# A change to a kernel

A Trainium2 kernel in Tile for eight cores. Each change is traced through the code before it is run; then its result is given, and at the end why.

## The inputs

From the reference program:

~~~python
kernel_name = 'mk_conv_preact_d1_conv_nchw64_f793cb'
~~~

The reference program's inputs, by name, type and shape, before any split over the cores:

~~~text
x: bfloat16 [8, 64, 224, 224]
L0_conv_W_id: bfloat16 [64, 64, 3, 3]
L0_conv_b_id: bfloat16 [64]
L0_conv_W_dl: bfloat16 [64, 64]
L0_conv_b_dl: bfloat16 [64]
L0_conv_W_al: bfloat16 [64, 64]
L0_conv_b_al: bfloat16 [64]
L0_conv_W1_low: bfloat16 [4, 64]
L0_conv_W2_low: bfloat16 [64, 4]
L0_conv_W_dh: bfloat16 [192, 192]
L0_conv_b_dh: bfloat16 [192]
L0_conv_W_ah: bfloat16 [192, 192]
L0_conv_b_ah: bfloat16 [192]
L0_conv_W1_high: bfloat16 [12, 192]
L0_conv_W2_high: bfloat16 [192, 12]
L0_conv_W_enc: bfloat16 [64, 256, 3, 3]
L0_conv_b_enc: bfloat16 [64]
~~~

## The kernel

This version passes the check below.

~~~python
import numpy as np
import ml_dtypes
import concourse.bass as bass
import concourse.tile as tile
from concourse import mybir
from concourse.libnrt import (
    PhysicalAddress,
    get_dma_mask_from_physical,
    logical_to_physical_core_id,
)
BF = mybir.dt.bfloat16
F32 = mybir.dt.float32
ALU = mybir.AluOpType
ACTF = mybir.ActivationFunctionType
AX = mybir.AxisListType
NC = 8
H = W = 224
C = 64
RS = H // NC
HALF = RS // 2
NK = HALF // 2
GN_N = 2 * H * W
EPS = 1e-5
DEC_LO = [-0.07576571478927333, -0.02963552764599851, 0.49761866763201545, 0.8037387518059161, 0.29785779560527736, -0.09921954357684722, -0.012603967262037833, 0.0322231006040427]
DEC_HI = [-0.0322231006040427, -0.012603967262037833, 0.09921954357684722, 0.29785779560527736, -0.8037387518059161, 0.49761866763201545, 0.02963552764599851, -0.07576571478927333]
MX = [0, 0, 6, 0, 0, 1, 1, 4, 5, 1, 3, 0, 0, 0, 3, 2]
MY = [0, 1, 0, 5, 2, 0, 2, 0, 0, 6, 0, 4, 6, 3, 5, 2]
def input_shard_spec():
    return {}
def _dilate(f, d):
    g = np.zeros((len(f) - 1) * d + 1)
    g[::d] = f
    return g
def _tables():
    base = np.convolve(_dilate(DEC_LO, 1), _dilate(DEC_LO, 2))
    gL = np.convolve(base, _dilate(DEC_LO, 4))
    gH = np.convolve(base, _dilate(DEC_HI, 4))
    n = H
    circ = {}
    for name, g in (("L", gL), ("H", gH)):
        m = np.zeros((n, n))
        for k, v in enumerate(g):
            m[np.arange(n), (np.arange(n) + k) % n] += v
        circ[name] = m
    def basis(u):
        b = np.cos(np.pi * u * (np.arange(n) + 0.5) / n) / np.sqrt(n)
        return b * np.sqrt(2.0) if u != 0 else b
    bs = np.stack([basis(u * 32) for u in range(7)], axis=1)
    proj = np.concatenate([circ["L"].T @ bs, circ["H"].T @ bs], axis=1)
    f = np.zeros((NC, 80, 2, 2, 74))
    for r in range(NC):
        for q in range(40):
            for par in range(2):
                rel = 2 * q + par if q < 39 else -2 + par
                for g in range(2):
                    dst = f[r, 40 * g + q, par, g]
                    for rho in range(30):
                        k = rel + 1 - rho
                        row = RS * r - 1 + rho
                        if 0 <= k < len(gL) and 0 <= row < H:
                            dst[2 * rho] = gL[k]
                            dst[2 * rho + 1] = gH[k]
                    if 0 <= rel < RS:
                        dst[60:74] = proj[RS * r + rel]
    ind = np.zeros((NC, 10, 4, W))
    for r in range(NC):
        for t, row in enumerate((RS * r, RS * r + 5, RS * r + 5, RS * r + RS - 1)):
            for dy in range(3):
                for dx in range(3):
                    for w in range(W):
                        ind[r, dy * 3 + dx, t, w] = 0 <= row + dy - 1 < H and 0 <= w + dx - 1 < W
            ind[r, 9, t, :] = 1
    hm = np.ones((NC, 128, 2))
    hm[0, :, 0] = 0
    hm[NC - 1, :, 1] = 0
    wf = np.zeros((112, 2, 462))
    for h in range(2):
        rows = slice(112 * h, 112 * h + 112)
        wf[:, h, 0:224] = circ["L"].T[rows]
        wf[:, h, 224:448] = circ["H"].T[rows]
        wf[:, h, 448:462] = proj[rows]
    psum = proj.sum(axis=0)
    d8 = (np.outer(psum, psum) / NC).reshape(2, 7, 2, 7).transpose(0, 2, 1, 3).reshape(196)
    dsum = np.array([bs[:, MX[g]].sum() * bs[:, MY[g]].sum() for g in range(16)])
    mask = np.zeros((49, 256))
    cf = np.zeros((128, 420))
    for o in range(256):
        g = o // 4 if o < 64 else (o - 64) // 12
        mask[MX[g] * 7 + MY[g], o] = 1
        if o < 64:
            cf[o, 384] = dsum[g]
        else:
            cf[(o - 64) % 96, 385 + (o - 64) // 96] = dsum[g]
    cf[:, 0:128] = np.kron(np.eye(64), np.ones((2, 2))) / GN_N
    for i in range(2):
        for c in range(64):
            for j in range(2):
                cf[i * 64 + c, 128 + 128 * i + j * 64 + c] = 1
    cf[:, 387] = 1.0
    gains = {"L": gL.sum(), "H": gH.sum()}
    for half, hh in enumerate("LH"):
        for kt, ww in enumerate("LH"):
            cf[64 * half : 64 * half + 64, 388 + kt] = -gains[hh] * gains[ww]
    for p in range(9):
        cf[p, 390 + p] = 1.0
    for p in range(128):
        cf[p, 400 + p % 2] = 1.0
        cf[p, 402 + p % 4] = 1.0
    cg = np.zeros((64, 452))
    cg[:, 0:196] = d8[None, :]
    cg[0:49, 196:452] = mask
    bf = ml_dtypes.bfloat16
    return dict(
        pf=f.reshape(NC, 80, 296).astype(bf),
        pi=ind.reshape(NC, 10, 896).astype(bf),
        hm=hm.astype(np.float32),
        wf=wf.reshape(112, 924).astype(bf),
        cf=cf.astype(np.float32),
        cg=cg.astype(np.float32),
        cb=np.eye(128).astype(bf),
    )
def kernel(tc, ins, outs):
    nc = tc.nc
    P = {k.replace("L0_conv_", ""): v for k, v in ins.items()}
    x = ins["x"]
    out = outs[0]
    T = _tables()
    dram = {k: nc.inline_tensor(v, name="tab_" + k) for k, v in T.items()}
    groups = [list(range(NC))]
    PE = nc.tensor
    V = nc.vector
    S = nc.scalar
    G = nc.gpsimd
    ET = mybir.EngineType
    from contextlib import ExitStack
    with ExitStack() as es:
        es.enter_context(tc.manual_schedule(engines={ET.PE, ET.Activation, ET.DVE, ET.SP}))
        cp = es.enter_context(tc.sbuf_pool(name="cp", bufs=1))
        pA = es.enter_context(tc.psum_pool(name="pA", bufs=2))
        pB = es.enter_context(tc.psum_pool(name="pB", bufs=2))
        pC = es.enter_context(tc.psum_pool(name="pC", bufs=2))
        pid = nc.sync.partition_id()
        X = [cp.tile([128, 30, W], BF, name=f"X{p}") for p in range(4)]
        S1 = cp.tile([112, 2, 74, 64], BF, name="S1")
        bands = cp.tile([128, 30, 2, W], BF, name="bands")
        E = cp.tile([128, NK, 448], BF, name="E")
        cfT = cp.tile([128, 420], F32, name="cfT")
        cgT = cp.tile([64, 452], F32, name="cgT")
        cbT = cp.tile([128, 128], BF, name="cbT")
        pfT = cp.tile([80, 296], BF, name="pfT")
        indT = cp.tile([128, 4, W], BF, name="indT")
        hmT = cp.tile([128, 2], F32, name="hmT")
        wfT = cp.tile([112, 924], BF, name="wfT")
        junk = cp.tile([128, 8, W], BF, name="junk")
        x0s = ExitStack()
        x0p = x0s.enter_context(tc.sbuf_pool(name="x0p", bufs=1))
        x0 = x0p.tile([80, 32, 2, W], BF, name="x0")
        WidN = x0p.tile([64, 576], BF, name="WidN")
        WencN = x0p.tile([64, 2304], BF, name="WencN")
        WalN = cp.tile([64, 64], BF, name="WalN")
        WahN = x0p.tile([96, 2, 192], BF, name="WahN")
        WdlN = cp.tile([64, 64], BF, name="WdlN")
        WdhN = x0p.tile([96, 2, 192], BF, name="WdhN")
        W1lN = cp.tile([4, 64], BF, name="W1lN")
        W1hN = cp.tile([12, 192], BF, name="W1hN")
        W2lN = cp.tile([64, 4], BF, name="W2lN")
        W2hN = cp.tile([96, 2, 12], BF, name="W2hN")
        bvec = cp.tile([128, 8], BF, name="bvec")
        Bt = cp.tile([128, 64], BF, name="Bt")
        wz = x0p.tile([128, 512], BF, name="wz")
        V.memset(wz[:], 0.0)
        V.memset(Bt[:], 0.0)
        V.memset(bvec[:], 0.0)
        V.memset(indT[:], 0.0)
        ident = cbT
        S.dma_start(out=cbT[:], in_=dram["cb"][:, :])
        S.dma_start(out=WdlN[:], in_=P["W_dl"][:, :])
        S.dma_start(out=WdhN[:], in_=P["W_dh"][:, :].rearrange("(k p) c -> p k c", k=2))
        S.dma_start(out=cfT[:], in_=dram["cf"][:, :])
        S.dma_start(out=cgT[:], in_=dram["cg"][:, :])
        xv = x[:, :, :, :].rearrange("b c (r q two) w -> b r q c two w", r=NC, two=2)
        xr = x[:, :, :, :].rearrange("b c (r h) w -> b c r h w", r=NC)
        nb1 = (pid + 1) % NC
        nb2 = (pid + 2) % NC
        nb7 = (pid + 7) % NC
        def load_rows(p, a, b):
            nc.sync.dma_start(
                out=X[p][:, 1 + a : 1 + b, :],
                in_=xr[2 * p : 2 * p + 2, :, bass.ds(pid, 1), a:b].rearrange("b c o h w -> (b c) (o h) w"),
            )
        def load_halo(p):
            nc.sync.dma_start(
                out=X[p][:, 0:1, :],
                in_=xr[2 * p : 2 * p + 2, :, bass.ds(nb7, 1), 27:28].rearrange("b c o h w -> (b c) (o h) w"),
            )
            nc.sync.dma_start(
                out=X[p][:, 29:30, :],
                in_=xr[2 * p : 2 * p + 2, :, bass.ds(nb1, 1), 0:1].rearrange("b c o h w -> (b c) (o h) w"),
            )
        def load_x0(blk, lo, n, q0, c0, c1):
            for g in range(2):
                nc.sync.dma_start(
                    out=x0[40 * g + lo : 40 * g + lo + n, c0:c1, :, :],
                    in_=xv[0, bass.ds(blk, 1), q0 : q0 + n, 32 * g + c0 : 32 * g + c1].rearrange("o q c t w -> (o q) c t w"),
                )
        load_rows(0, 0, 14)
        load_rows(0, 14, 28)
        nc.sync.dma_start(out=pfT[:], in_=dram["pf"][bass.ds(pid, 1), :, :].rearrange("o p e -> (o p) e"))
        load_x0(nb7, 39, 1, 13, 0, 32)
        for c0, c1 in ((0, 9), (9, 21), (21, 32)):
            load_x0(pid, 0, 14, 0, c0, c1)
            load_x0(nb1, 14, 14, 0, c0, c1)
            load_x0(nb2, 28, 11, 0, c0, c1)
        nc.sync.dma_start(out=wfT[:], in_=dram["wf"][:, :])
        nc.sync.dma_start(out=hmT[:], in_=dram["hm"][bass.ds(pid, 1), :, :].rearrange("o p e -> (o p) e"))
        load_halo(0)
        nc.sync.dma_start(out=WencN[:], in_=P["W_enc"][:, :, :, :].rearrange("o c a b -> o (c a b)"))
        nc.sync.dma_start(out=WidN[:], in_=P["W_id"][:, :, :, :].rearrange("o c a b -> o (c a b)"))
        nc.sync.dma_start(out=WalN[:], in_=P["W_al"][:, :])
        nc.sync.dma_start(out=WahN[:], in_=P["W_ah"][:, :].rearrange("(k p) c -> p k c", k=2))
        nc.sync.dma_start(out=indT[0:10], in_=dram["pi"][bass.ds(pid, 1), :, :].rearrange("o p (a b) -> (o p) a b", a=4))
        for p in range(1, 4):
            load_rows(p, 0, 14)
            load_rows(p, 14, 28)
            load_halo(p)
        G.dma_start(out=W1lN[:], in_=P["W1_low"][:, :])
        G.dma_start(out=W1hN[:], in_=P["W1_high"][:, :])
        G.dma_start(out=W2lN[:], in_=P["W2_low"][:, :])
        G.dma_start(out=W2hN[:], in_=P["W2_high"][:, :].rearrange("(k p) c -> p k c", k=2))
        col = lambda nm, a, b: P[nm][a:b].rearrange("(p one) -> p one", one=1)
        G.dma_start(out=bvec[0:64, 1:2], in_=col("b_dl", 0, 64))
        G.dma_start(out=bvec[0:96, 2:3], in_=col("b_dh", 0, 96))
        G.dma_start(out=bvec[0:96, 3:4], in_=col("b_dh", 96, 192))
        G.dma_start(out=bvec[0:64, 0:1], in_=col("b_id", 0, 64))
        G.dma_start(out=bvec[64:128, 0:1], in_=col("b_id", 0, 64))
        G.dma_start(out=bvec[0:64, 4:5], in_=col("b_al", 0, 64))
        G.dma_start(out=bvec[0:96, 5:6], in_=col("b_ah", 0, 96))
        G.dma_start(out=bvec[0:96, 6:7], in_=col("b_ah", 96, 192))
        G.dma_start(out=Bt[9:10, :], in_=P["b_enc"][:].rearrange("(one p) -> one p", one=1))
        Gm = cfT[:, 0:128]
        Rm = [cfT[:, 128:256], cfT[:, 256:384]]
        DCOL = cfT[0:96, 384:387]
        ONE = cfT[:, 387:388]
        NGAIN = cfT[:, 388:390]
        I9 = cfT[0:9, 390:399]
        SEL2 = cfT[:, 400:402]
        SEL4 = cfT[:, 402:406]
        D8 = cgT[:, 0:196]
        MASK = cgT[0:49, 196:452]
        def warm(n):
            for _ in range(n):
                ps = pA.tile([128, 512], F32, name="psWm", tag="a")
                PE.matmul(ps[:], wz[:, 0:128], wz[:], start=True, stop=True)
        W1T = cp.tile([96, 3, 12], BF, name="W1T")
        W2T = cp.tile([12, 3, 96], BF, name="W2T")
        WdT = cp.tile([64, 4, 192], BF, name="WdT")
        Wt = cp.tile([128, 9, 64], BF, name="Wt")
        WencT = x0p.tile([96, 3, 9, 64], BF, name="WencT")
        id2 = cp.tile([128, 64], BF, name="id2")
        bv = cp.tile([128, 8], F32, name="bv")
        bdD = cp.tile([96, 3], F32, name="bdD")
        V.memset(W1T[:], 0.0)
        V.memset(W2T[:], 0.0)
        V.memset(WencT[64:96, 0], 0.0)
        spl = ((0, 5), (5, 9))
        def id_transposes(s):
            t0, t1 = spl[s]
            ps = pA.tile([128, 8, 64], F32, name="psW", tag="a")
            for t in range(t0, t1):
                for hh in range(2):
                    PE.matmul(ps[64 * hh : 64 * hh + 64, t - t0, :], WidN[:, t::9], ident[0:64, 0:64], start=True, stop=True)
            V.tensor_copy(Wt[:, t0:t1], ps[:, 0 : t1 - t0, :])
        def enc_transposes(blk, s):
            k0, kn = ((0, 64), (64, 96), (160, 96))[blk]
            t0, t1 = spl[s]
            ps = pA.tile([128, 8, 64], F32, name="psE", tag="a")
            for t in range(t0, t1):
                PE.matmul(ps[0:kn, t - t0, :], WencN[:, k0 * 9 + t : (k0 + kn) * 9 : 9], ident[0:64, 0:64], start=True, stop=True)
            S.copy(WencT[0:kn, blk, t0:t1], ps[0:kn, 0 : t1 - t0, :])
        def wd_transposes():
            ps = pA.tile([128, 512], F32, name="psM", tag="a")
            PE.matmul(ps[0:64, 0:64], WdlN[:], ident[0:64, 0:64], start=True, stop=True)
            for k in range(2):
                PE.matmul(ps[0:64, 192 + 96 * k : 288 + 96 * k], WdhN[:, k, 0::3], ident[0:96, 0:96], start=True, stop=True)
            V.tensor_copy(WdT[:, 0, 0:64], ps[0:64, 0:64])
            V.tensor_copy(WdT[:, 1, :], ps[0:64, 192:384])
            ps = pA.tile([128, 512], F32, name="psM", tag="a")
            for b in range(1, 3):
                for k in range(2):
                    PE.matmul(ps[0:64, 192 * (b - 1) + 96 * k : 192 * (b - 1) + 96 * k + 96], WdhN[:, k, b::3], ident[0:96, 0:96], start=True, stop=True)
            V.tensor_copy(WdT[:, 2:4, :], ps[0:64, 0:384].rearrange("p (a b) -> p a b", a=2))
        def mlp_transposes():
            ps = pA.tile([128, 512], F32, name="psM", tag="a")
            PE.matmul(ps[0:64, 0:4], W1lN[:], ident[0:4, 0:4], start=True, stop=True)
            for k in range(2):
                PE.matmul(ps[0:96, 12 + 12 * k : 24 + 12 * k], W1hN[:, 96 * k : 96 * k + 96], ident[0:12, 0:12], start=True, stop=True)
            PE.matmul(ps[0:4, 64:128], W2lN[:], ident[0:64, 0:64], start=True, stop=True)
            for k in range(2):
                PE.matmul(ps[0:12, 128 + 96 * k : 224 + 96 * k], W2hN[:, k, :], ident[0:96, 0:96], start=True, stop=True)
            V.tensor_copy(W1T[0:64, 0, 0:4], ps[0:64, 0:4])
            V.tensor_copy(W1T[:, 1:3, :], ps[0:96, 12:36].rearrange("p (a b) -> p a b", a=2))
            V.tensor_copy(W2T[0:4, 0, 0:64], ps[0:4, 64:128])
            V.tensor_copy(W2T[:, 1:3, :], ps[0:12, 128:320].rearrange("p (a b) -> p a b", a=2))
        st = cp.tile([128, 4, 2], F32, name="st")
        sa = cp.tile([128, 4, 2], F32, name="sa")
        bn = cp.tile([128, 4, 14, 6], F32, name="bn")
        mv = cp.tile([128, 4, 3], F32, name="mv")
        def stat_v(p, q):
            V.bn_stats(bn[:, p, q], X[p][:, 1 + 2 * q : 3 + 2 * q, :].rearrange("p a b -> p (a b)"))
        def stat_a(p, na):
            src = X[p][:, 29 - na : 29, :]
            S.activation(junk[:, 0:na], src, ACTF.Square, accum_out=sa[:, p, 1:2])
            S.activation(junk[:, 0:na], src, ACTF.Identity, accum_out=sa[:, p, 0:1])
        def stat_end(p, na):
            nd = RS - na
            V.bn_aggr(mv[:, p, 0:2], bn[:, p, 0 : nd // 2])
            V.scalar_tensor_tensor(mv[:, p, 2:3], mv[:, p, 0:1], mv[:, p, 0:1], mv[:, p, 1:2], ALU.mult, ALU.add)
            if na:
                V.scalar_tensor_tensor(st[:, p, 0:1], mv[:, p, 0:1], float(nd * W), sa[:, p, 0:1], ALU.mult, ALU.add)
                V.scalar_tensor_tensor(st[:, p, 1:2], mv[:, p, 2:3], float(nd * W), sa[:, p, 1:2], ALU.mult, ALU.add)
            else:
                V.tensor_scalar(st[:, p, :], mv[:, p, 0:3:2], float(nd * W), None, ALU.mult)
        def allgather(dst, src):
            with tc.collective(replica_groups=groups, sems=1, shared_outs=[dst]) as cc:
                inc = cc.remote_dma_broadcast_einops(dst, src, remote_sem=cc.sems[0], repeat="R v e -> S (R v) e")
                cc.wait_inc(cc.sems[0], inc, acquire=[dst])
        def exchange(p0, n):
            nv = 2 * n
            ps = pC.tile([128, 512], F32, name="psX", tag="c")
            PE.matmul(ps[0:nv, 0:128], st[:, p0 : p0 + n, :].rearrange("p a b -> p (a b)"), Gm, start=True, stop=True)
            mine = cp.tile([nv, 128], F32, name=f"mine{p0}")
            V.tensor_copy(mine[:], ps[0:nv, 0:128])
            every = cp.tile([8 * nv, 128], F32, name=f"every{p0}")
            allgather(every[:], mine[:])
            return every
        mean = cp.tile([128, 5], F32, name="mean")
        rstd = cp.tile([128, 5], F32, name="rstd")
        sdv = cp.tile([128, 5], F32, name="sdv")
        shift = cp.tile([128, 5], F32, name="shift")
        cbias = cp.tile([128, 2, 4], F32, name="cbias")
        Wc = cp.tile([128, 4, 64], BF, name="Wc")
        edge = cp.tile([128, 4, 4], F32, name="edge")
        dummy = cp.tile([1, 1], F32, name="dummy")
        def affine(ps, cols, n, after=None):
            src = ps[:, 0 : 2 * n].rearrange("p (a b) -> p a b", b=2)
            sc = cp.tile([128, 2, n], F32, name=f"sc{cols.start}")
            dm = mean[:, cols]
            V.tensor_copy(dm, src[:, :, 0])
            V.tensor_tensor(sc[:, 0], dm, dm, ALU.mult)
            V.tensor_tensor(sc[:, 1], src[:, :, 1], sc[:, 0], ALU.subtract)
            V.tensor_scalar(sc[:, 1], sc[:, 1], 0.0, EPS, ALU.max, ALU.add)
            S.activation(sdv[:, cols], sc[:, 1], ACTF.Sqrt)
            if after:
                after()
            V.reciprocal(rstd[:, cols], sdv[:, cols])
            V.scalar_tensor_tensor(shift[:, cols], dm, -1.0, rstd[:, cols], ALU.mult, ALU.mult)
        def fold(p0, n):
            sl = slice(p0, p0 + n)
            ps2 = pC.tile([128, 512], F32, name="psR2", tag="c")
            for i in range(2):
                PE.matmul(ps2[:, 4 * i : 4 * i + n], Rm[i], mean[:, sl], start=True, stop=True)
            V.tensor_scalar(cbias[:, :, sl], ps2[:, 0:8].rearrange("p (a b) -> p a b", a=2)[:, :, 0:n], bv[:, 0:1], None, ALU.add)
            for p in range(p0, p0 + n):
                V.scalar_tensor_tensor(Wc[:, p, :], id2[:], sdv[:, p : p + 1], Wt[:, 4, :], ALU.mult, ALU.add)
        def norm_halo(p):
            for e in range(2):
                V.tensor_tensor(edge[:, p, 2 * e : 2 * e + 1], rstd[:, p : p + 1], hmT[:, e : e + 1], ALU.mult)
                V.tensor_tensor(edge[:, p, 2 * e + 1 : 2 * e + 2], shift[:, p : p + 1], hmT[:, e : e + 1], ALU.mult)
                row = 29 * e
                V.tensor_scalar(X[p][:, row, :], X[p][:, row, :], edge[:, p, 2 * e : 2 * e + 1], edge[:, p, 2 * e + 1 : 2 * e + 2], ALU.mult, ALU.add)
        def norm(p, a, b):
            V.tensor_scalar(X[p][:, a:b, :], X[p][:, a:b, :], rstd[:, p : p + 1], shift[:, p : p + 1], ALU.mult, ALU.add)
        fv = pfT[:].rearrange("p (a b) -> p a b", a=2)
        S1e = [S1[:, h].rearrange("p k (g c) -> p c g k", g=2) for h in range(2)]
        ev = [0]
        def step1(c0, n):
            for h in range(2):
                ps = pB.tile([128, 512], F32, name="ps1", tag=f"b{ev[0] % 2}")
                for ci in range(n):
                    for par in range(2):
                        PE.matmul(
                            ps[0:112, 148 * ci : 148 * ci + 148],
                            x0[:, c0 + ci, par, 112 * h : 112 * h + 112],
                            fv[:, par, :],
                            start=par == 0,
                            stop=par == 1,
                        )
                eng = S.copy if ev[0] % 2 else V.tensor_copy
                eng(S1e[h][:, c0 : c0 + n], ps[0:112, 0 : 148 * n].rearrange("p (c g k) -> p c g k", g=2, k=74))
                ev[0] += 1
        bsh = cp.tile([128, 2, 3], F32, name="bsh")
        scl = cp.tile([128, 3], F32, name="scl")
        def step2(rho):
            ps = pC.tile([128, 512], F32, name="ps2", tag="c")
            for h in range(2):
                PE.matmul(ps[:, 0:448], S1[:, h, 2 * rho : 2 * rho + 2, :].rearrange("p a b -> p (a b)"), wfT[:, 462 * h : 462 * h + 448], start=h == 0, stop=h == 1)
            e = 1 if rho == 0 else 2 if rho == 29 else 0
            for kt in range(2):
                S.activation(bands[:, rho, kt, :], ps[:, 224 * kt : 224 * kt + 224], ACTF.Identity, bias=bsh[:, kt, e : e + 1], scale=scl[:, e : e + 1])
        rng = {0: (slice(1, 224), slice(0, 223)), 1: (slice(0, 224), slice(0, 224)), 2: (slice(0, 223), slice(1, 224))}
        taps = [4, 1, 7, 0, 3, 6, 2, 5, 8]
        Weff = cp.tile([128, 2, 9, 64], BF, name="Weff")
        lk = cp.tile([128, 448], F32, name="lk")
        def enc(k):
            ps = pA.tile([128, 2, W], F32, name="psEn", tag="a")
            for n, (kt, t) in enumerate([(kt, t) for kt in range(2) for t in taps]):
                dy, dx = divmod(t, 3)
                oc, ic = rng[dx]
                for j in range(2):
                    r0 = 14 * j + 2 * k + dy
                    PE.matmul(ps[64 * j : 64 * j + 64, :, oc], Weff[:, kt, t, :], bands[:, r0 : r0 + 2, kt, ic], start=n == 0, stop=False)
            for j in range(2):
                t0 = 0 if (j == 0 and k == 0) else 2 if (j == 1 and k == NK - 1) else 1
                PE.matmul(ps[64 * j : 64 * j + 64], Bt[:], indT[:, t0 : t0 + 2, :], start=False, stop=True)
            pf = ps[:].rearrange("p a b -> p (a b)")
            S.activation(lk[:], pf, ACTF.Copy, scale=0.01)
            V.tensor_tensor(E[:, k, :], pf, lk[:], ALU.max)
        def conv(k, p):
            pt = [pB.tile([128, 512], F32, name=f"pt{i}", tag=f"b{i}") for i in range(2)]
            for n, t in enumerate(taps):
                dy, dx = divmod(t, 3)
                oc, ic = rng[dx]
                for j in range(2):
                    for i in range(2):
                        r0 = 14 * j + 2 * k + dy
                        hs = slice(64 * i, 64 * i + 64)
                        w = Wc[hs, p, :] if t == 4 else Wt[hs, t, :]
                        PE.matmul(
                            pt[i][64 * j : 64 * j + 64, 0:448].rearrange("p (a b) -> p a b", a=2)[:, :, oc],
                            w,
                            X[p][hs, r0 : r0 + 2, ic],
                            start=n == 0,
                            stop=n == 8,
                        )
            return pt
        def evict(k, p, pt, stage, pp):
            for i in range(2):
                V.scalar_tensor_tensor(stage[:, pp, i, :], pt[i][:, 0:448], cbias[:, i, p : p + 1], E[:, k, :], ALU.add, ALU.add)
        warm(10)
        wd_transposes()
        S.activation(dummy[:], wz[0:1, 0:1], ACTF.Sqrt)
        NA = 8
        for q in range(10):
            stat_v(0, q)
        stat_a(0, NA)
        stat_end(0, NA)
        for c0 in (0, 3, 6):
            step1(c0, 3)
        ev0 = exchange(0, 1)
        for c0 in (9, 12, 15, 18):
            step1(c0, 3)
        mlp_transposes()
        V.tensor_copy(bv[:], bvec[:])
        V.tensor_tensor(bdD[:], bv[0:96, 1:4], DCOL, ALU.mult)
        V.tensor_copy(id2[0:64, :], ident[0:64, 0:64])
        V.tensor_copy(id2[64:128, :], ident[64:128, 64:128])
        for c0 in (21, 24):
            step1(c0, 3)
        psd = pC.tile([128, 512], F32, name="psd", tag="c")
        PE.matmul(psd[:, 0:2], ev0[:], SEL2[0:16, :], start=True, stop=True)
        PE.matmul(psd[0:64, 2:4], ev0[:, 0:64], SEL2[0:16, :], start=True, stop=True)
        PE.matmul(psd[64:128, 2:4], ev0[:, 0:64], SEL2[0:16, :], start=True, stop=True)
        src = psd[:, 0:4].rearrange("p (a b) -> p a b", b=2)
        sc = cp.tile([128, 2, 2], F32, name="sc0")
        c5 = slice(0, 5, 4)
        V.tensor_copy(mean[:, c5], src[:, :, 0])
        V.tensor_tensor(sc[:, 0], mean[:, c5], mean[:, c5], ALU.mult)
        V.tensor_tensor(sc[:, 1], src[:, :, 1], sc[:, 0], ALU.subtract)
        V.tensor_scalar(sc[:, 1], sc[:, 1], 0.0, EPS, ALU.max, ALU.add)
        S.activation(sdv[:, c5], sc[:, 1], ACTF.Sqrt)
        step1(27, 3)
        step1(30, 2)
        m0, a0 = mean[:, 4:5], rstd[:, 4:5]
        V.reciprocal(rstd[:, c5], sdv[:, c5])
        WdS = cp.tile([64, 4, 192], BF, name="WdS")
        nm0 = cp.tile([64, 1], F32, name="nm0")
        V.tensor_scalar(WdS[:, 0, 0:64], WdT[:, 0, 0:64], rstd[0:64, 4:5], None, ALU.mult)
        V.tensor_scalar(WdS[:, 1:4, :], WdT[:, 1:4, :], rstd[0:64, 4:5], None, ALU.mult)
        V.tensor_scalar(nm0[:], mean[0:64, 4:5], -1.0, None, ALU.mult)
        S.activation(dummy[:], wz[0:1, 0:1], ACTF.Sigmoid)
        psz = pC.tile([128, 512], F32, name="psz", tag="c")
        psz4 = psz[0:64, 0:196].rearrange("p (h a u v) -> p h a u v", h=2, a=2, u=7)
        for hu in range(2):
            for u in range(7):
                for h in range(2):
                    PE.matmul(
                        psz4[:, hu, :, u, :],
                        S1[:, h, 60 + 7 * hu + u, :],
                        wfT[:, 462 * h + 448 : 462 * h + 462],
                        start=h == 0,
                        stop=h == 1,
                    )
        zg = cp.tile([64, 4, 49], BF, name="zg")
        V.scalar_tensor_tensor(zg[:].rearrange("p a b -> p (a b)"), D8, nm0[:], psz[0:64, 0:196], ALU.mult, ALU.add)
        V.tensor_copy(scl[:, 0:1], a0)
        for e in range(2):
            V.tensor_tensor(scl[:, 1 + e : 2 + e], a0, hmT[:, e : e + 1], ALU.mult)
        for kt in range(2):
            V.tensor_scalar(bsh[:, kt, :], scl[:], m0, NGAIN[:, kt : kt + 1], ALU.mult, ALU.mult)
        enc_transposes(0, 0)
        psp = pA.tile([128, 512], F32, name="psp", tag="a")
        PE.matmul(psp[0:49, 0:64], zg[:, 0, :], WdS[:, 0, 0:64], start=True, stop=True)
        for b in range(3):
            PE.matmul(psp[0:49, 64:256], zg[:, 1 + b, :], WdS[:, 1 + b, :], start=b == 0, stop=b == 2)
        pm = x0p.tile([49, 256], F32, name="pm")
        V.tensor_tensor(pm[:], psp[0:49, 0:256], MASK, ALU.mult)
        step2(0)
        psy = pA.tile([128, 512], F32, name="psy", tag="a")
        PE.matmul(psy[0:1, 0:256], ONE[0:49, :], pm[:], start=True, stop=True)
        ymine = x0p.tile([1, 256], F32, name="ymine")
        V.tensor_copy(ymine[:], psy[0:1, 0:256])
        yall = cp.tile([8, 256], F32, name="yall")
        allgather(yall[:], ymine[:])
        step2(1)
        step2(2)
        step2(3)
        V.scalar_tensor_tensor(shift[:, 0:1], mean[:, 0:1], -1.0, rstd[:, 0:1], ALU.mult, ALU.mult)
        norm_halo(0)
        norm(0, 1, 29)
        id_transposes(0)
        id_transposes(1)
        psq = pC.tile([128, 512], F32, name="psq", tag="c")
        for k, o0 in enumerate((0, 64, 160)):
            PE.matmul(psq[0:96, k : k + 1], yall[:, o0 : o0 + 96], ONE[0:8, :], start=True, stop=True)
        yv = cp.tile([96, 3], BF, name="yv")
        V.tensor_tensor(yv[:], psq[0:96, 0:3], bdD[:], ALU.add)
        step2(14)
        psh = pC.tile([128, 512], F32, name="psh", tag="c")
        PE.matmul(psh[0:12, 0:1], W1T[:, 0, :], yv[:, 0:1], start=True, stop=True)
        for k in range(2):
            PE.matmul(psh[0:12, 1:2], W1T[:, 1 + k, :], yv[:, 1 + k : 2 + k], start=k == 0, stop=k == 1)
        hid = cp.tile([12, 2], BF, name="hid")
        V.tensor_scalar(hid[:], psh[0:12, 0:2], 0.0, None, ALU.max)
        enc_transposes(0, 1)
        pss = pC.tile([128, 512], F32, name="pss", tag="c")
        PE.matmul(pss[0:96, 0:1], W2T[:, 0, :], hid[:, 0:1], start=True, stop=True)
        for k in range(2):
            PE.matmul(pss[0:96, 1 + k : 2 + k], W2T[:, 1 + k, :], hid[:, 1:2], start=True, stop=True)
        sg = cp.tile([96, 3], F32, name="sg")
        S.activation(sg[:], pss[0:96, 0:3], ACTF.Sigmoid)
        S.activation(dummy[:], wz[0:1, 0:1], ACTF.Sqrt)
        for blk in range(1, 3):
            for s in range(2):
                enc_transposes(blk, s)
        sWl = x0p.tile([64, 64], BF, name="sWl")
        sWh = x0p.tile([96, 2, 192], BF, name="sWh")
        sba = x0p.tile([96, 3, 9], BF, name="sba")
        V.tensor_scalar(sWl[:], WalN[:], sg[0:64, 0:1], None, ALU.mult)
        for k in range(2):
            V.tensor_scalar(sWh[:, k], WahN[:, k], sg[:, 1 + k : 2 + k], None, ALU.mult)
        for blk in range(3):
            V.tensor_scalar(sba[:, blk], ONE[0:96, :].to_broadcast([96, 9]), sg[:, blk : blk + 1], bv[0:96, 4 + blk : 5 + blk], ALU.mult, ALU.mult)
        for kt in range(2):
            for s, (t0, t1) in enumerate(spl):
                ps = pA.tile([128, 8, 64], F32, name="psF", tag="a")
                if kt == 0:
                    PE.matmul(ps[0:64, 0 : t1 - t0, :], sWl[:], WencT[0:64, 0, t0:t1, :], start=True, stop=True)
                    hb = ((64, 1),)
                else:
                    hb = ((0, 0), (64, 2))
                for p0, b in hb:
                    for k in range(2):
                        PE.matmul(ps[p0 : p0 + 64, 0 : t1 - t0, :], sWh[:, k, b::3], WencT[:, 1 + k, t0:t1, :], start=k == 0, stop=k == 1)
                (S.copy if s else V.tensor_copy)(Weff[:, kt, t0:t1], ps[:, 0 : t1 - t0, :])
        for rho in (15, 16, 17):
            step2(rho)
        b9 = x0p.tile([9, 9, 64], F32, name="b9")
        for t0, t1 in spl:
            ps9 = pC.tile([128, 8, 64], F32, name="ps9", tag="c")
            for blk in range(3):
                PE.matmul(ps9[0:9, 0 : t1 - t0, :], sba[:, blk, :], WencT[:, blk, t0:t1, :], start=blk == 0, stop=blk == 2)
            V.tensor_tensor(b9[:, t0:t1], ps9[0:9, 0 : t1 - t0, :], I9[:, t0:t1].rearrange("p (a one) -> p a one", one=1).to_broadcast([9, t1 - t0, 64]), ALU.mult)
        with nc.allow_low_precision("bias row"):
            V.tensor_reduce(Bt[0:9, :], b9[:].rearrange("p t o -> p o t"), AX.X, ALU.add)
        x0s.close()
        stg = es.enter_context(tc.sbuf_pool(name="stg", bufs=3))
        lnd = es.enter_context(tc.sbuf_pool(name="lnd", bufs=2))
        ov = out[:, :, :, :].rearrange("b o (r j k) w -> r j o b (k w)", r=NC, j=2)
        nship = [0]
        def ship(k, p0, n, stage):
            nb = 2 * n
            land = lnd.tile([128, 7, 4, 448], BF, name="land")
            inc = sum(
                get_dma_mask_from_physical(logical_to_physical_core_id(r, 0), logical_to_physical_core_id(0, 0)).bit_count()
                for r in range(1, NC)
            )
            with tc.collective(
                replica_groups=groups, sems=1, shared_outs=[land[:]], alternate_barrier_sems=True, stream=f"ship{nship[0] % 2}"
            ) as cc:
                nship[0] += 1
                for arm in tc.SwitchCoreId([ET.Pool, ET.SP], n=128):
                    lg = arm.logical
                    r = lg % NC
                    if r == 0:
                        cc.wait_entry_barrier(synchronizes=[land[:]])
                        cc.wait_inc(cc.sems[0], inc, acquire=[land[:]])
                        for rr in range(NC):
                            for j in range(2):
                                src = (
                                    stage[64 * j : 64 * j + 64, 0:n].rearrange("p a b e -> p (a b) e")
                                    if rr == 0
                                    else land[64 * j : 64 * j + 64, rr - 1, 0:nb]
                                )
                                nc.sync.dma_start(
                                    out=ov[rr, j, :, 2 * p0 : 2 * p0 + nb, 448 * k : 448 * k + 448],
                                    in_=src,
                                )
                    else:
                        tgt = PhysicalAddress.from_phys(logical_to_physical_core_id(lg - r, arm.node_id_4), node_id=arm.node_id_4)
                        mask = get_dma_mask_from_physical(arm.pa.phys, tgt.phys)
                        cc.remote_dma(
                            land[:, r - 1, 0:nb].rearrange("p a e -> p (a e)"),
                            stage[:, 0:n].rearrange("p a b e -> p (a b e)"),
                            remote_sem=cc.sems[0],
                            pid=tgt.pnc,
                            routing_id=tgt.rid,
                            dma_engine_mask=mask,
                        )
        def new_stage():
            return stg.tile([128, 2, 2, 448], BF, name="stage")
        fold(0, 1)
        enc(0)
        pt = conv(0, 0)
        stage = new_stage()
        evict(0, 0, pt, stage, 0)
        ship(0, 0, 1, stage)
        for q in range(10):
            stat_v(1, q)
        stat_a(1, NA)
        stat_end(1, NA)
        ev1 = exchange(1, 1)
        for rho in (4, 5, 18, 19):
            step2(rho)
        for p in (2, 3):
            for q in range(10):
                stat_v(p, q)
            stat_a(p, NA)
            stat_end(p, NA)
        ev2 = exchange(2, 2)
        psr = pC.tile([128, 512], F32, name="psr", tag="c")
        PE.matmul(psr[:, 0:2], ev1[:], SEL2[0:16, :], start=True, stop=True)
        affine(psr, slice(1, 2), 1)
        fold(1, 1)
        norm_halo(1)
        norm(1, 1, 29)
        pt = conv(0, 1)
        stage = new_stage()
        evict(0, 1, pt, stage, 0)
        ship(0, 1, 1, stage)
        enc(1)
        psr = pC.tile([128, 512], F32, name="psr", tag="c")
        PE.matmul(psr[:, 0:4], ev2[:], SEL4[0:32, :], start=True, stop=True)
        affine(psr, slice(2, 4), 2)
        fold(2, 2)
        for p in (2, 3):
            norm_halo(p)
            norm(p, 1, 29)
        units = [(0, 1)] + [(k, hh) for k in range(1, NK) for hh in range(2)]
        for k, hh in units:
            stage = new_stage()
            for pp in range(2):
                pt = conv(k, 2 * hh + pp)
                evict(k, 2 * hh + pp, pt, stage, pp)
                if hh == 0 and pp == 0 and k < NK - 1:
                    for rho in (2 * k + 4, 2 * k + 5, 2 * k + 18, 2 * k + 19):
                        if rho < 14 or rho > 17:
                            step2(rho)
            if hh == 0 and k < NK - 1:
                enc(k + 1)
            ship(k, 2 * hh, 2, stage)
~~~

## The check

Each version is built for the chip and then run in the instruction-level simulator with its race detector on. The run must end, and the outputs must be finite and agree with the reference within bounds. A version can fail by a data race, a semaphore race, a deadlock, NaN or inf, wrong values, a read of memory that it has not written, or a refusal by the build. The simulator fills memory that was never written with NaN and refuses most reads of bytes that still belong to an earlier tile. Tile gives a tile its slot at its first write; tiles of one tag take their slots in the order in which the code first writes them, while other ready work may be reordered; a deadlock over slots is found when the kernel is built.

## Change 1, to the kernel above

~~~diff
--- before.py
+++ after.py
@@ -167,7 +167,7 @@
         W2hN = cp.tile([96, 2, 12], BF, name="W2hN")
         bvec = cp.tile([128, 8], BF, name="bvec")
         Bt = cp.tile([128, 64], BF, name="Bt")
-        wz = x0p.tile([128, 512], BF, name="wz")
+        wz = cp.tile([128, 512], BF, name="wz")
         V.memset(wz[:], 0.0)
         V.memset(Bt[:], 0.0)
         V.memset(bvec[:], 0.0)
@@ -197,9 +197,9 @@
                 out=X[p][:, 29:30, :],
                 in_=xr[2 * p : 2 * p + 2, :, bass.ds(nb1, 1), 0:1].rearrange("b c o h w -> (b c) (o h) w"),
             )
-        def load_x0(blk, lo, n, q0, c0, c1):
+        def load_x0(blk, lo, n, q0, c0, c1, eng=nc.sync):
             for g in range(2):
-                nc.sync.dma_start(
+                eng.dma_start(
                     out=x0[40 * g + lo : 40 * g + lo + n, c0:c1, :, :],
                     in_=xv[0, bass.ds(blk, 1), q0 : q0 + n, 32 * g + c0 : 32 * g + c1].rearrange("o q c t w -> (o q) c t w"),
                 )
@@ -341,6 +341,7 @@
         Wc = cp.tile([128, 4, 64], BF, name="Wc")
         edge = cp.tile([128, 4, 4], F32, name="edge")
         dummy = cp.tile([1, 1], F32, name="dummy")
+        oneb = cp.tile([128, 1], BF, name="oneb")
         def affine(ps, cols, n, after=None):
             src = ps[:, 0 : 2 * n].rearrange("p (a b) -> p a b", b=2)
             sc = cp.tile([128, 2, n], F32, name=f"sc{cols.start}")
@@ -436,8 +437,9 @@
         def evict(k, p, pt, stage, pp):
             for i in range(2):
                 V.scalar_tensor_tensor(stage[:, pp, i, :], pt[i][:, 0:448], cbias[:, i, p : p + 1], E[:, k, :], ALU.add, ALU.add)
-        warm(10)
+        warm(14)
         wd_transposes()
+        warm(12)
         S.activation(dummy[:], wz[0:1, 0:1], ACTF.Sqrt)
         NA = 8
         for q in range(10):
@@ -446,16 +448,16 @@
         stat_end(0, NA)
         for c0 in (0, 3, 6):
             step1(c0, 3)
+            warm(1)
         ev0 = exchange(0, 1)
         for c0 in (9, 12, 15, 18):
             step1(c0, 3)
-        mlp_transposes()
+            warm(1)
         V.tensor_copy(bv[:], bvec[:])
         V.tensor_tensor(bdD[:], bv[0:96, 1:4], DCOL, ALU.mult)
         V.tensor_copy(id2[0:64, :], ident[0:64, 0:64])
         V.tensor_copy(id2[64:128, :], ident[64:128, 64:128])
-        for c0 in (21, 24):
-            step1(c0, 3)
+        V.tensor_copy(oneb[:], ONE)
         psd = pC.tile([128, 512], F32, name="psd", tag="c")
         PE.matmul(psd[:, 0:2], ev0[:], SEL2[0:16, :], start=True, stop=True)
         PE.matmul(psd[0:64, 2:4], ev0[:, 0:64], SEL2[0:16, :], start=True, stop=True)
@@ -463,20 +465,30 @@
         src = psd[:, 0:4].rearrange("p (a b) -> p a b", b=2)
         sc = cp.tile([128, 2, 2], F32, name="sc0")
         c5 = slice(0, 5, 4)
+        step1(21, 3)
         V.tensor_copy(mean[:, c5], src[:, :, 0])
         V.tensor_tensor(sc[:, 0], mean[:, c5], mean[:, c5], ALU.mult)
         V.tensor_tensor(sc[:, 1], src[:, :, 1], sc[:, 0], ALU.subtract)
         V.tensor_scalar(sc[:, 1], sc[:, 1], 0.0, EPS, ALU.max, ALU.add)
         S.activation(sdv[:, c5], sc[:, 1], ACTF.Sqrt)
-        step1(27, 3)
-        step1(30, 2)
+        step1(24, 3)
         m0, a0 = mean[:, 4:5], rstd[:, 4:5]
         V.reciprocal(rstd[:, c5], sdv[:, c5])
         WdS = cp.tile([64, 4, 192], BF, name="WdS")
         nm0 = cp.tile([64, 1], F32, name="nm0")
+        V.tensor_scalar(nm0[:], mean[0:64, 4:5], -1.0, None, ALU.mult)
         V.tensor_scalar(WdS[:, 0, 0:64], WdT[:, 0, 0:64], rstd[0:64, 4:5], None, ALU.mult)
         V.tensor_scalar(WdS[:, 1:4, :], WdT[:, 1:4, :], rstd[0:64, 4:5], None, ALU.mult)
-        V.tensor_scalar(nm0[:], mean[0:64, 4:5], -1.0, None, ALU.mult)
+        step1(27, 3)
+        mlp_transposes()
+        V.tensor_copy(scl[:, 0:1], a0)
+        for e in range(2):
+            V.tensor_tensor(scl[:, 1 + e : 2 + e], a0, hmT[:, e : e + 1], ALU.mult)
+        for kt in range(2):
+            V.tensor_scalar(bsh[:, kt, :], scl[:], m0, NGAIN[:, kt : kt + 1], ALU.mult, ALU.mult)
+        V.scalar_tensor_tensor(shift[:, 0:1], mean[:, 0:1], -1.0, rstd[:, 0:1], ALU.mult, ALU.mult)
+        norm_halo(0)
+        step1(30, 2)
         S.activation(dummy[:], wz[0:1, 0:1], ACTF.Sigmoid)
         psz = pC.tile([128, 512], F32, name="psz", tag="c")
         psz4 = psz[0:64, 0:196].rearrange("p (h a u v) -> p h a u v", h=2, a=2, u=7)
@@ -492,54 +504,46 @@
                     )
         zg = cp.tile([64, 4, 49], BF, name="zg")
         V.scalar_tensor_tensor(zg[:].rearrange("p a b -> p (a b)"), D8, nm0[:], psz[0:64, 0:196], ALU.mult, ALU.add)
-        V.tensor_copy(scl[:, 0:1], a0)
-        for e in range(2):
-            V.tensor_tensor(scl[:, 1 + e : 2 + e], a0, hmT[:, e : e + 1], ALU.mult)
-        for kt in range(2):
-            V.tensor_scalar(bsh[:, kt, :], scl[:], m0, NGAIN[:, kt : kt + 1], ALU.mult, ALU.mult)
-        enc_transposes(0, 0)
-        psp = pA.tile([128, 512], F32, name="psp", tag="a")
+        warm(1)
+        psp = pC.tile([128, 512], F32, name="psp", tag="c")
         PE.matmul(psp[0:49, 0:64], zg[:, 0, :], WdS[:, 0, 0:64], start=True, stop=True)
         for b in range(3):
             PE.matmul(psp[0:49, 64:256], zg[:, 1 + b, :], WdS[:, 1 + b, :], start=b == 0, stop=b == 2)
-        pm = x0p.tile([49, 256], F32, name="pm")
+        pm = x0p.tile([49, 256], BF, name="pm")
         V.tensor_tensor(pm[:], psp[0:49, 0:256], MASK, ALU.mult)
-        step2(0)
-        psy = pA.tile([128, 512], F32, name="psy", tag="a")
-        PE.matmul(psy[0:1, 0:256], ONE[0:49, :], pm[:], start=True, stop=True)
+        id_transposes(0)
+        psy = pC.tile([128, 512], F32, name="psy", tag="c")
+        PE.matmul(psy[0:1, 0:256], oneb[0:49, :], pm[:], start=True, stop=True)
         ymine = x0p.tile([1, 256], F32, name="ymine")
         V.tensor_copy(ymine[:], psy[0:1, 0:256])
         yall = cp.tile([8, 256], F32, name="yall")
         allgather(yall[:], ymine[:])
-        step2(1)
-        step2(2)
-        step2(3)
-        V.scalar_tensor_tensor(shift[:, 0:1], mean[:, 0:1], -1.0, rstd[:, 0:1], ALU.mult, ALU.mult)
-        norm_halo(0)
-        norm(0, 1, 29)
-        id_transposes(0)
+        norm(0, 1, 15)
+        norm(0, 15, 29)
+        for rho in (0, 1, 2, 3):
+            step2(rho)
         id_transposes(1)
-        psq = pC.tile([128, 512], F32, name="psq", tag="c")
+        fold(0, 1)
+        psq = pB.tile([128, 512], F32, name="psq", tag="b0")
         for k, o0 in enumerate((0, 64, 160)):
             PE.matmul(psq[0:96, k : k + 1], yall[:, o0 : o0 + 96], ONE[0:8, :], start=True, stop=True)
         yv = cp.tile([96, 3], BF, name="yv")
         V.tensor_tensor(yv[:], psq[0:96, 0:3], bdD[:], ALU.add)
         step2(14)
-        psh = pC.tile([128, 512], F32, name="psh", tag="c")
+        psh = pB.tile([128, 512], F32, name="psh", tag="b1")
         PE.matmul(psh[0:12, 0:1], W1T[:, 0, :], yv[:, 0:1], start=True, stop=True)
         for k in range(2):
             PE.matmul(psh[0:12, 1:2], W1T[:, 1 + k, :], yv[:, 1 + k : 2 + k], start=k == 0, stop=k == 1)
         hid = cp.tile([12, 2], BF, name="hid")
         V.tensor_scalar(hid[:], psh[0:12, 0:2], 0.0, None, ALU.max)
-        enc_transposes(0, 1)
-        pss = pC.tile([128, 512], F32, name="pss", tag="c")
+        step2(15)
+        pss = pB.tile([128, 512], F32, name="pss", tag="b0")
         PE.matmul(pss[0:96, 0:1], W2T[:, 0, :], hid[:, 0:1], start=True, stop=True)
         for k in range(2):
             PE.matmul(pss[0:96, 1 + k : 2 + k], W2T[:, 1 + k, :], hid[:, 1:2], start=True, stop=True)
         sg = cp.tile([96, 3], F32, name="sg")
         S.activation(sg[:], pss[0:96, 0:3], ACTF.Sigmoid)
-        S.activation(dummy[:], wz[0:1, 0:1], ACTF.Sqrt)
-        for blk in range(1, 3):
+        for blk in range(3):
             for s in range(2):
                 enc_transposes(blk, s)
         sWl = x0p.tile([64, 64], BF, name="sWl")
@@ -548,8 +552,8 @@
         V.tensor_scalar(sWl[:], WalN[:], sg[0:64, 0:1], None, ALU.mult)
         for k in range(2):
             V.tensor_scalar(sWh[:, k], WahN[:, k], sg[:, 1 + k : 2 + k], None, ALU.mult)
-        for blk in range(3):
-            V.tensor_scalar(sba[:, blk], ONE[0:96, :].to_broadcast([96, 9]), sg[:, blk : blk + 1], bv[0:96, 4 + blk : 5 + blk], ALU.mult, ALU.mult)
+        step2(16)
+        step2(17)
         for kt in range(2):
             for s, (t0, t1) in enumerate(spl):
                 ps = pA.tile([128, 8, 64], F32, name="psF", tag="a")
@@ -562,8 +566,9 @@
                     for k in range(2):
                         PE.matmul(ps[p0 : p0 + 64, 0 : t1 - t0, :], sWh[:, k, b::3], WencT[:, 1 + k, t0:t1, :], start=k == 0, stop=k == 1)
                 (S.copy if s else V.tensor_copy)(Weff[:, kt, t0:t1], ps[:, 0 : t1 - t0, :])
-        for rho in (15, 16, 17):
-            step2(rho)
+        for blk in range(3):
+            V.tensor_scalar(sba[:, blk], ONE[0:96, :].to_broadcast([96, 9]), sg[:, blk : blk + 1], bv[0:96, 4 + blk : 5 + blk], ALU.mult, ALU.mult)
+        pt = conv(0, 0)
         b9 = x0p.tile([9, 9, 64], F32, name="b9")
         for t0, t1 in spl:
             ps9 = pC.tile([128, 8, 64], F32, name="ps9", tag="c")
@@ -572,14 +577,12 @@
             V.tensor_tensor(b9[:, t0:t1], ps9[0:9, 0 : t1 - t0, :], I9[:, t0:t1].rearrange("p (a one) -> p a one", one=1).to_broadcast([9, t1 - t0, 64]), ALU.mult)
         with nc.allow_low_precision("bias row"):
             V.tensor_reduce(Bt[0:9, :], b9[:].rearrange("p t o -> p o t"), AX.X, ALU.add)
-        x0s.close()
-        stg = es.enter_context(tc.sbuf_pool(name="stg", bufs=3))
-        lnd = es.enter_context(tc.sbuf_pool(name="lnd", bufs=2))
+        pools = {}
         ov = out[:, :, :, :].rearrange("b o (r j k) w -> r j o b (k w)", r=NC, j=2)
         nship = [0]
-        def ship(k, p0, n, stage):
+        def ship(k, b0, n, stage):
             nb = 2 * n
-            land = lnd.tile([128, 7, 4, 448], BF, name="land")
+            land = pools["lnd"].tile([128, 7, 4, 448], BF, name="land")
             inc = sum(
                 get_dma_mask_from_physical(logical_to_physical_core_id(r, 0), logical_to_physical_core_id(0, 0)).bit_count()
                 for r in range(1, NC)
@@ -602,7 +605,7 @@
                                     else land[64 * j : 64 * j + 64, rr - 1, 0:nb]
                                 )
                                 nc.sync.dma_start(
-                                    out=ov[rr, j, :, 2 * p0 : 2 * p0 + nb, 448 * k : 448 * k + 448],
+                                    out=ov[rr, j, :, b0 : b0 + nb, 448 * k : 448 * k + 448],
                                     in_=src,
                                 )
                     else:
@@ -617,26 +620,25 @@
                             dma_engine_mask=mask,
                         )
         def new_stage():
-            return stg.tile([128, 2, 2, 448], BF, name="stage")
-        fold(0, 1)
+            return pools["stg"].tile([128, 2, 2, 448], BF, name="stage")
+        S.activation(dummy[:], wz[0:1, 0:1], ACTF.Sqrt)
+        x0s.close()
+        pools["stg"] = es.enter_context(tc.sbuf_pool(name="stg", bufs=3))
+        pools["lnd"] = es.enter_context(tc.sbuf_pool(name="lnd", bufs=2))
+        for q in range(7):
+            stat_v(1, q)
         enc(0)
-        pt = conv(0, 0)
         stage = new_stage()
         evict(0, 0, pt, stage, 0)
         ship(0, 0, 1, stage)
-        for q in range(10):
+        for q in range(7, 10):
             stat_v(1, q)
         stat_a(1, NA)
         stat_end(1, NA)
-        ev1 = exchange(1, 1)
         for rho in (4, 5, 18, 19):
             step2(rho)
-        for p in (2, 3):
-            for q in range(10):
-                stat_v(p, q)
-            stat_a(p, NA)
-            stat_end(p, NA)
-        ev2 = exchange(2, 2)
+        ev1 = exchange(1, 1)
+        enc(1)
         psr = pC.tile([128, 512], F32, name="psr", tag="c")
         PE.matmul(psr[:, 0:2], ev1[:], SEL2[0:16, :], start=True, stop=True)
         affine(psr, slice(1, 2), 1)
@@ -646,8 +648,32 @@
         pt = conv(0, 1)
         stage = new_stage()
         evict(0, 1, pt, stage, 0)
-        ship(0, 1, 1, stage)
-        enc(1)
+        ship(0, 2, 1, stage)
+        state = dict(enc=1, step2=1)
+        def chunk(k, hh, mid=None):
+            stage = new_stage()
+            for pp in range(2):
+                pt = conv(k, 2 * hh + pp)
+                evict(k, 2 * hh + pp, pt, stage, pp)
+                if pp == 0 and mid:
+                    mid()
+            ship(k, 4 * hh, 2, stage)
+        def nxt(k):
+            for rho in (2 * k + 2, 2 * k + 3, 2 * k + 16, 2 * k + 17):
+                if rho < 14 or rho > 17:
+                    step2(rho)
+            enc(k)
+        def stats23(p):
+            for q in range(10):
+                stat_v(p, q)
+            stat_a(p, NA)
+            stat_end(p, NA)
+        chunk(1, 0, lambda: nxt(2))
+        stats23(2)
+        chunk(2, 0, lambda: nxt(3))
+        stats23(3)
+        ev2 = exchange(2, 2)
+        chunk(3, 0)
         psr = pC.tile([128, 512], F32, name="psr", tag="c")
         PE.matmul(psr[:, 0:4], ev2[:], SEL4[0:32, :], start=True, stop=True)
         affine(psr, slice(2, 4), 2)
@@ -655,16 +681,13 @@
         for p in (2, 3):
             norm_halo(p)
             norm(p, 1, 29)
-        units = [(0, 1)] + [(k, hh) for k in range(1, NK) for hh in range(2)]
-        for k, hh in units:
-            stage = new_stage()
-            for pp in range(2):
-                pt = conv(k, 2 * hh + pp)
-                evict(k, 2 * hh + pp, pt, stage, pp)
-                if hh == 0 and pp == 0 and k < NK - 1:
-                    for rho in (2 * k + 4, 2 * k + 5, 2 * k + 18, 2 * k + 19):
-                        if rho < 14 or rho > 17:
-                            step2(rho)
-            if hh == 0 and k < NK - 1:
-                enc(k + 1)
-            ship(k, 2 * hh, 2, stage)
+        chunk(0, 1, lambda: nxt(4))
+        chunk(1, 1)
+        chunk(4, 0, lambda: nxt(5))
+        chunk(2, 1)
+        chunk(5, 0, lambda: nxt(6))
+        chunk(3, 1)
+        chunk(6, 0)
+        chunk(4, 1)
+        chunk(5, 1)
+        chunk(6, 1)
~~~

### Trace

1. The diff, in order.
   - `wz` moves from `x0p` to `cp` (1024 B per partition).
   - `load_x0` gains `eng=nc.sync`; no call passes another value.
   - New tile `oneb` [128,1] BF.
   - `warm` counts change, and single warms are added on tag `a`.
   - `mlp_transposes` moves after `step1(27, 3)`. The late `step1` calls interleave with the `psd` chain.
   - `scl`, `bsh`, `shift[:, 0:1]` and `norm_halo(0)` move earlier.
   - `psp` and `psy` move from tag `a` to `c`, and `pm` becomes BF. `psq`, `psh`, `pss` move from `c` to `b0`, `b1`, `b0`.
   - `fold(0,1)`, `step2(15..17)`, `enc_transposes(0, ·)`, `sba` and `conv(0,0)` move.
   - `ship` takes a batch offset. The pools open through the dict `pools`, after the dummy Sqrt.
   - The tail becomes `chunk`/`nxt`/`stats23` calls, with `ev2` after four ships.

2. Space. `cp` grows by 1024 B plus the small `oneb`. The large `cp` tiles are X 53760, S1 18944, bands 26880, E 6272, and tables with `junk` about 11.6 KB, giving about 117.4 KB. Weff, lk, Wt, WdT, WdS, bn and the rest add roughly 14 KB. Afterwards `stg` takes 3 × 3584 = 10752 B and `lnd` takes 2 × 25088 = 50176 B. The total is near 192 KB (decimal), against about 213 KB usable by the Trainium skill's SBUF page. The `x0p` phase is smaller, since its 28672 B `x0` and weights are below the 60928 B of the late pools. PSUM stays at 2 (`a`) + 2 + 2 (`b0`, `b1`) + 2 (`c`) = 8 banks.

3. Does anything touch an `x0p` tile after `x0s.close()`? Its tiles are x0, WidN, WencN, WahN, WdhN, WencT, pm, ymine, sWl, sWh, sba and b9. The last reader is `V.tensor_reduce(Bt[0:9, :], b9...)`, before the close. `conv(0,0)`, `enc`, `fold` and the stats use only `cp` tiles. `new_stage` and `ship` are called only after both dict entries are set. `land`, which the remote writes fill, is declared in its collective's `shared_outs=[land[:]]`.

4. Early producers under the new order. `scl` reads `a0 = rstd[:, 4:5]`, written by `V.reciprocal(rstd[:, c5], ...)` above, and `bsh` reads `scl` and `m0`. `m0` is written at the `mean` copy. `hmT` comes from an SP DMA issued at the start, with no dependence on these V instructions. `norm_halo(0)` reads `shift[:, 0:1]`, computed in the line before it, and halo rows 0 and 29 come from `load_halo(0)`. The `psd` matmuls finish reading `ev0` before `step1(21, 3)`, which uses only pB. The slot of `psd` is released by the two V reads, which wait on nothing later.

5. Is `psy` legal and filled? `V.tensor_copy(oneb[:], ONE)` writes all 128 rows before `oneb[0:49, :]`. Both operands are BF, with contraction 49 and an F32 output of 256 columns, which fits one bank. Does the BF `pm` lose values? Each column of MASK has one nonzero, so each core's contribution is rounded once to 8 significant bits. `zg` and `yv` are already BF, and the result enters an MLP and sigmoid. The rounding is of the size already present, so large errors do not follow.

6. Tag `c` sequence: psd, psz, psp, psy, then step2(0..3), psR2. With two slots, psy needs psz released, and `zg` reads it before psp's matmul. step2(0) needs psp released, and `pm` read it before psy. Each release lies earlier on the in-order V queue than anything waiting for the slot. `warm(1)` tiles are never read, so the matmul itself is their last access.

7. Tags `b0`/`b1`: psq and pss on b0, psh on b1, each read by V or ACT at once. Then `pt = conv(0, 0)` takes one of each and holds them until `evict(0, 0, ...)` after `enc(0)`. Between the two, ps9 is on `c` and enc is on `a`, so no third or fourth b slot is asked for. No cycle forms.

8. `conv(0,0)` inputs. `norm(0,1,15)` and `norm(0,15,29)` cover rows 1 to 28, and the halo is done. Wt comes from both `id_transposes`. `fold(0,1)` runs after `id_transposes(0)`, whose range 0 to 4 contains the tap `Wt[:, 4, :]` it reads. sdv, id2 and bv are written. `cbias` reads psum columns 0 and 4 only, the two written for n = 1.

9. Attention chain. W1T and W2T are now written after `step1(27,3)`, still before psh and pss. `enc_transposes` for blk 0 to 2 fills WencT before the psF matmuls, and rows 64 to 95 of block 0 were zeroed. `sba` follows `sg` and precedes ps9. All nine taps of Weff are written for kt 0 and 1, and `Bt` precedes `enc(0)`.

10. Bands by hand. Before `enc(0)`: 0 to 3 and 14 to 17, which are its rows. Before `enc(1)`: 4, 5, 18, 19; it reads 2..5 and 16..19. `nxt(2)` makes 6, 7, 20, 21; enc(2) reads 4..7 and 18..21. `nxt(4)` makes 10, 11, 24, 25. `nxt(6)` skips 14 and 15, already made, and makes 28, 29; enc(6) reads 12..15 and 26..29. No band is missing.

11. E and X in the tail. `chunk(1,0)` uses E[1] from the earlier `enc(1)`. Chunks (2,0), (3,0), (4,0), (5,0), (6,0) each follow their `nxt`, the last in `chunk(5,0)`. Every hh = 0 chunk follows `norm(1, 1, 29)`. The first hh = 1 chunk follows fold and norm of p = 2, 3, whose stats were taken beforehand. Units are (0; b0=0), (0; b0=2), (0,1) and (1..6, 0/1), each once. `ship` offsets 0, 2, 4·hh match the old `2 * p0`.

12. Can `ev2`, now after four ships, lock? All cores run the same collective order: ev0, yall, ship, ev1, ship, ship, ship, ev2. Core 0's `wait_inc` on a ship needs only peers' sends. Those follow from stages computed without ev2, because chunks (1,0) and (2,0) use X[0] and X[1]. The third `land` needs the first's output DMAs, which also do not need ev2. The fourth stage, `chunk(2,0)`, reuses the first slot, which needs only the first ship's send or core 0's output DMA. `chunk(3,0)`'s ship follows ev2, and ev2's input needs only stats.

13. Could the exchange now between ships meet another collective's semaphore? `ship` alternates `ship0`/`ship1` with `alternate_barrier_sems=True`, and the parity of `nship` is untouched. `allgather` names no stream, as before. The internals of the collective barrier are not printed, so this rests on the unchanged per-collective `sems=1` and the equal order on all cores.

14. Weighing. No fault follows from the printed lines. The riskiest new accesses are the long-held `pt` of `conv(0,0)` and the later `ev2`. The first is closed by `enc` being on `a` and `ps9` on `c`. The second is closed by chunks 1 to 2 at hh = 0 needing nothing from `ev2`. A pass is expected, with collective barrier reuse as the remaining risk.

Verdict before the run: it passes the check (chance of passing: 83 in 100).

### Result

The version passed the check.

## Why change 1 passed

A near version read memory that it had not written, or went out of bounds:

~~~text
concourse.bass_interp.WorkerFailure: Worker process crashed during simulation: 1 (exit code 1), 2 (exit code 1), 3 (exit code 1), 4 (exit code 1), 5 (exit code 1), 6 (exit code 1), 7 (exit code 1), 8 (exit code 1)
Worker 1 raised RuntimeError: Attempt to read data for sbuf tensor Wc_228 (id: 52) accessed memory that's uninitialized
(The other workers' errors are in this exception's `raised`, and on stderr.)
~~~

From that version to this one:

~~~diff
--- before.py
+++ after.py
@@ -524,4 +524,5 @@
             step2(rho)
         id_transposes(1)
+        fold(0, 1)
         psq = pB.tile([128, 512], F32, name="psq", tag="b0")
         for k, o0 in enumerate((0, 64, 160)):
@@ -577,5 +578,4 @@
         with nc.allow_low_precision("bias row"):
             V.tensor_reduce(Bt[0:9, :], b9[:].rearrange("p t o -> p o t"), AX.X, ALU.add)
-        fold(0, 1)
         pools = {}
         ov = out[:, :, :, :].rearrange("b o (r j k) w -> r j o b (k w)", r=NC, j=2)
~~~

The easiest place to break was the hoisted `pt = conv(0, 0)`. Its first tap is 4 (`taps = [4, 1, 7, ...]`), where the weight is `Wc[hs, p, :] if t == 4`, so it reads `Wc[:, 0, :]`. Only `fold(0, 1)` writes that slice, in `V.scalar_tensor_tensor(Wc[:, p, :], id2[:], ...)`.

Before the change `fold(0, 1)` stood ahead of `enc(0)` and `conv(0, 0)`. The change moves the conv up, before the `b9` block, and puts the fold higher still, after `id_transposes(1)`. The fold's own inputs are ready there: `Wt[:, 4, :]` comes from `id_transposes(0)`, whose range is taps 0 to 4; `sdv`, `mean`, `id2` and `bv` were written earlier.

The near version kept the fold after the `tensor_reduce` into `Bt`, hence after the conv. Its message names the tensor, `Wc_228`, as uninitialized. The differing lines only move the fold, so the tap-4 read is pinned.

The deciding rule comes from the code and the message: a read written ahead of its only writer has no producer to wait for, so the simulator meets unwritten bytes. Ordering follows traced accesses and does not repair a misplaced call.

On a chip. No chip run of this version is shown, and a pass in the simulator leaves that open.

The trace in hindsight. The forecast was right. Step 8 decided it by listing `fold(0,1)` among the inputs of `conv(0,0)`, though it never names `Wc`, and step 14 ranks other risks higher.

Step 2, "roughly 14 KB": the remaining `cp` tiles, `wz` aside, come to over 16 KB (`every` and `mine` 3072 B, `yall` 1024 B), so the total is near 196 KB, not 192; the fit still holds.

Step 6, "Each release lies earlier on the in-order V queue": the `step2` banks are released by `S.activation`, so releases lie on V and ACT.

Step 13 rested on unprinted barrier internals. The pass settles, for the simulator, that doubt, the slots held by `pt` and the later `ev2`.

To carry over. When a convolution is hoisted above its old place, list each tile its taps read, special-case weights such as `Wc` included, and check that the call writing each slice is still traced first.
